# A change to a kernel

A Trainium2 kernel in raw Bass. Each change is traced through the code before it is run; then its result is given, and at the end why.

## The inputs

From the reference program:

~~~python
kernel_name = 'mk_xattn_ffn_d1_seqx_r4_0ca18f'
~~~

The reference program's inputs, by name, type and shape:

~~~text
x: float32 [16, 128, 1024]
ctx_4096: float32 [16, 128, 1024]
L0_xattn_Wq: float32 [512, 128]
L0_xattn_Wk: float32 [512, 128]
L0_xattn_Wv: float32 [512, 128]
L0_xattn_Wo: float32 [128, 512]
L0_xattn_bo: float32 [128]
L0_xattn_g: float32 [1, 128, 1]
L0_ffn_Wq: float32 [64, 1024]
L0_ffn_Wr: float32 [48, 64]
L0_ffn_aux_keys: float32 [256, 64]
L0_ffn_aux_values: float32 [256, 1024]
L0_ffn_Wvd: float32 [64, 1024]
L0_ffn_Wvu: float32 [1024, 64]
L0_ffn_Wu1: float32 [256, 1024]
L0_ffn_bu1: float32 [256]
L0_ffn_Wu2: float32 [1, 256]
L0_ffn_bu2: float32 [1]
L0_ffn_gate_w1: float32 []
L0_ffn_gate_bias: float32 []
L0_ffn_log_rel: float32 [256]
~~~

## The kernel

This version passes the check below. Parts that the changes do not touch are left out, as marked.

~~~python
import concourse.bass as bass
from concourse import mybir
from contextlib import ExitStack
F32 = mybir.dt.float32
F32R = mybir.dt.float32r
ALU = mybir.AluOpType
ACT = mybir.ActivationFunctionType
AX = mybir.AxisListType.X
P = 128
B = 16
C = 128
N = 1024
H, DH = 8, 64
HD = H * DH
T = HD // P
J = N // P
HALF = N // 2
PAIR = 2 * H
EARLY = 8
YB = 4
BY_VECTOR = 4
BLK = 32
QUAD = P // BLK
MOVED = 16 * QUAD * QUAD
BY_BLOCKS = (0, 1)
BY_PE = tuple(i for i in range(4) if i not in BY_BLOCKS)
OUT_ORDER = BY_PE + BY_BLOCKS
RESIDUAL_BY_VECTOR = B - 3
LN_EPS = 1e-5
NORM_FLOOR = 1e-24
BOT, RDIM, NSLOT, TOPK, VB = 64, 48, 256, 8, 64
UH = N // 4
UQ = UH + BOT
NEG = -3.0e38
TAU_LOW, TAU_HIGH, EARLY_EXIT = 0.5, 2.0, 0.05
def wait(engine, sem, value):
    if value > 0:
        engine.wait_ge(sem, value)
def place(h):
    return (h % 2) * (H // 2) + h // 2
def turned_by_pe(b, i):
    return len(BY_PE) * b + sum(t <= i for t in BY_PE)
def attention_ffn_kernel(nc, x, ctx_rows, ctx_cols, WqT_raw, WkT_raw, Wv_rows, WoT_rows, bo_row, g_col, Wuq_cols,
# ... lines 44 to 46 left out
    with ctx:
        def sb(name, shape, dt=F32, scope=ctx):
            return scope.enter_context(nc.sbuf_tensor(name, shape, dt))
        def sem(name):
            return ctx.enter_context(nc.semaphore(name))
        X = sb("x_all", [P, B, N])
# ... lines 53 to 55 left out
        mv2 = sb("mv2", [P, B, 2])
        rstd2 = sb("rstd2", [P, B, 1])
        nb2 = sb("nb2", [P, B, 1])
        one_rstd2 = sb("one_rstd2", [P, B, 1])
        VV = sb("VV", [P, NSLOT // P, P])
        scoreB = sb("scoreB", [P, 2 * NSLOT])
        q_hd = sb("q_hd", [P, 4, N])
        qs_sb = sb("qs_sb", [P, 2, N])
        qt = sb("qt", [P, len(BY_BLOCKS), N])
        junk = sb("junk", [P, 4, C])
        mt_sb = sb("mt_sb", [P, 2, T, C])
        o_sb = sb("o_sb", [P, 2, J, C])
        xn = sb("xn", [P, N])
        bo_bc = sb("bo_bc", [P, C])
        g_in = sb("g_in", [P, 1])
        gs = sb("gs", [P, 1])
        qm = sb("qm", [P, PAIR])
        qsum = sb("qsum", [P, PAIR])
        qrec = sb("qrec", [P, 2, PAIR])
        nkm = sb("nkm", [P, T])
        ksum = sb("ksum", [P, 2, T])
        krec = sb("krec", [P, T])
        l2 = sb("l2", [P, J])
        rn = sb("rn", [P, J])
        st1 = sb("st1", [P, 12])
        st2 = sb("st2", [P, 12])
        mv1 = sb("mv1", [P, B, 2])
        osum = sb("osum", [P, 2])
        nm2 = sb("nm2", [P, 2])
        ssq = sb("ssq", [P, 1])
        ve = sb("ve", [P, 1])
        ve2 = sb("ve2", [P, 1])
        l2c = sb("l2c", [P, J])
        rstd = sb("rstd", [P, 1])
        nb = sb("nb", [P, 1])
        mr = sb("mr", [P, 1])
        mr2 = sb("mr2", [P, 1])
        att = ExitStack()
        ctx_in = sb("ctx_in", [P, N], scope=att)
        ctx_hi = sb("ctx_hi", [P, 2, N], F32R, att)
        ctx_lo = sb("ctx_lo", [P, 2, N], F32R, att)
        WkT = [sb(f"WkT{s}", [P, HD], F32R, att) for s in ("_hi", "_lo")]
        ek = sb("ek", [P, 2, N], scope=att)
        kt = sb("kt", [P, T, N], scope=att)
        xn_hi = sb("xn_hi", [P, 2, N], F32R, att)
        xn_lo = sb("xn_lo", [P, 2, N], F32R, att)
# ... lines 102 to 105 left out
        U = sb("U", [P, H, C], scope=att)
        att.close()
        q_turned = nc.dram_tensor("q_turned", (2, P, QUAD, T * P), F32, kind="Internal").ap()
# ... lines 109 to 159 left out
        def ps(name, shape):
            return ctx.enter_context(nc.psum_tensor(name, shape, F32))
# ... lines 162 to 167 left out
        def k_psum(b, i):
            return q_slot if b == 0 and i % 2 else k_slot
        def unit_psum(b):
            return gm if b < EARLY else turn[:, b % 2 * HALF:(b % 2 + 1) * HALF]
        def early_step(b, i):
            return 4 * (b - B - 1) + i
# ... lines 174 to 176 left out
        def score_psum(b):
            return k_slot[:, b * HALF:(b + 1) * HALF] if b < 2 else small[b % 2]
        def query_psum(b):
            return q_slot[:, b % 2 * HALF:b % 2 * HALF + P] if b >= B - 2 else small[b % 2][:, 0:P]
        def queries(b):
            if b == B:
                return range(B - 2, B)
            return range(2 * (b - EARLY - 1), 2 * (b - EARLY))
        def last_parts(b):
            return [slice(0, HALF), slice(HALF, N)] if b == B - 1 else [slice(0, N)]
        logtotal_psum = gm[:, HALF - 1:HALF]
        k_weights_in = sem("k_weights_in")
        q_weights_in = sem("q_weights_in")
        head_weights_in = sem("head_weights_in")
        ident_in = sem("ident_in")
        side_in = sem("side_in")
        values_in = sem("values_in")
        table_in = sem("table_in")
        log_rel_in = sem("log_rel_in")
        x_in = [sem(f"x_in{k}") for k in range(2)]
        ctx_loaded = sem("ctx_loaded")
        ctxT_in = [sem(f"ctxT_in{k}") for k in range(2)]
        wuq_in = sem("wuq_in")
        ffn_in = sem("ffn_in")
        wvu_in = sem("wvu_in")
        out_stored = [sem(f"out_stored{k}") for k in range(YB)]
        consts = sem("consts")
        k_weights = sem("k_weights")
        q_weights = sem("q_weights")
        gs_done = sem("gs_done")
        u_prod = sem("u_prod")
        u_done = sem("u_done")
        vv_prod = sem("vv_prod")
        vv_copied = sem("vv_copied")
        rk_prod = sem("rk_prod")
        rk_copied = sem("rk_copied")
        b1_prod = sem("b1_prod")
        score_ready = sem("score_ready")
        score_zeros = sem("score_zeros")
        x_stats = sem("x_stats")
        x_mv = sem("x_mv")
        x_ve = sem("x_ve")
        x_rstd = sem("x_rstd")
        x_mr = sem("x_mr")
        x_nb = sem("x_nb")
        x_norm = sem("x_norm")
        x_hi = sem("x_hi")
        x_split = sem("x_split")
        ctx_hi_done = sem("ctx_hi_done")
        ctx_lo_done = sem("ctx_lo_done")
# ... lines 227 to 235 left out
        m_prod = sem("m_prod")
        mt_copied = sem("mt_copied")
        mt_biased = sem("mt_biased")
        q_prod = sem("q_prod")
# ... lines 240 to 257 left out
        l2_sum = sem("l2_sum")
# ... lines 259 to 316 left out
        PERIODS = B + 3
        TABLES, FFN_DMAS = 3, 5
        def has(b):
            return 0 <= b < B
        def moved(b):
            return MOVED * b - MOVED // 2 if b else 0
        @block.sync
        def _(sp):
            def load_ctx(b):
                wait(sp, ctx_hi_done, b)
                wait(sp, ctx_lo_done, b)
                sp.dma_start(ctx_in[:, :], ctx_rows[b]).then_inc(ctx_loaded, 16)
            def load_ctxT(b):
                wait(sp, g_prod, 2 * (b - 1))
                sp.dma_start(ctxT[:, b % 2, :, :], ctx_cols[b]).then_inc(ctxT_in[b % 2], 16)
            def load_x(b):
                sp.dma_start(X[:, b, :], x[b]).then_inc(x_in[b % 2], 16)
            def move_k(b, half):
                sp.wait_ge(k_T, 4 * b + 2 * half + 2)
                wait(sp, g_prod, 2 * (b - 1) + half + 1)
                for q in range(QUAD):
                    for a in range(QUAD // 2 if b == 0 else QUAD):
                        sp.dma_start(ekT[q * BLK:(q + 1) * BLK, 2 * half:2 * half + 2, a, :],
                                     kt[a * BLK:(a + 1) * BLK, 2 * half:2 * half + 2,
                                        q * J * BLK:(q + 1) * J * BLK]).then_inc(k_moved[half], 16)
            def q_out(b):
                sp.wait_ge(q_blocks, 2 * b + 2)
                wait(sp, q_back, 16 * QUAD * (b - 1))
                sp.dma_start(q_turned[b % 2].rearrange("p q x -> p (q x)"),
                             qt[:, :, :].rearrange("p i x -> p (i x)")).then_inc(q_written, 16)
            def q_in(b):
                if b == 0:
                    sp.wait_ge(k_weights, 2)
                    sp.wait_ge(q_weights, 2)
                    sp.wait_ge(u_prod, 1)
                sp.wait_ge(q_written, 16 * (b + 1))
                wait(sp, o_prod, 4 * b)
                for q in range(QUAD):
                    sp.dma_start(q_hd[q * BLK:(q + 1) * BLK, 0:2, :].rearrange("r i (a x) -> r (i a) x", a=2),
                                 q_turned[b % 2, :, q, :].rearrange("(a r) x -> r a x", a=QUAD)).then_inc(q_back, 16)
            def ffn_tables():
                for half in range(2):
                    sp.wait_ge(k_moved[half], moved(B))
                sp.dma_start(bu1[:, :], bu1_row.broadcast_to([P, UH])).then_inc(ffn_in, 16)
                sp.wait_ge(q_prod, 4 * B)
                sp.wait_ge(g_prod, 2 * B)
                sp.wait_ge(m_prod, B)
                for src, dst in ((Wu2_row.broadcast_to([P, UH]), Wu2[:, :]),
                                 (bu2_row.broadcast_to([P, 1]), bu2[:, :]),
# ... lines 366 to 374 left out
            sp.dma_start(WoT_in, WoT_rows).then_inc(head_weights_in, 16)
            load_ctxT(0)
            load_ctx(1)
            load_x(1)
            sp.dma_start(ident[:, :], identity).then_inc(ident_in, 16)
            sp.dma_start(bo_bc[:, :], bo_row.broadcast_to([P, C])).then_inc(side_in, 16)
            sp.dma_start(g_in[:, :], g_col).then_inc(side_in, 16)
            load_ctxT(1)
            for b in range(B + 1):
                if 2 <= b + 1 < B:
                    load_x(b + 1)
                if has(b):
                    move_k(b, 0)
                if has(b - 1):
                    q_out(b - 1)
                if 2 <= b < B:
                    load_ctxT(b)
                if 2 <= b + 2 < B:
                    load_ctx(b + 2)
                if has(b - 1):
                    q_in(b - 1)
                if has(b):
                    move_k(b, 1)
                else:
                    ffn_tables()
            for b in range(B - BY_VECTOR):
# ... lines 401 to 411 left out
        def _(pe):
            def product(dst, lhs, rhs):
                nc.tensor.matmul(dst, lhs[0], rhs[0], start=True, stop=False)
                nc.tensor.matmul(dst, lhs[1], rhs[0], start=False, stop=False)
                return nc.tensor.matmul(dst, lhs[0], rhs[1], start=False, stop=True)
            def k_tile(b, i):
                pe.wait_ge(ctx_lo_done, b + 1)
                wait(pe, k_exp, 4 * b + i - (4 * b + i <= 4))
                for n in range(2):
                    cols = slice(n * HALF, (n + 1) * HALF)
                    last = product(k_psum(b, i)[:, cols], [w[:, i * P:(i + 1) * P] for w in WkT],
                                   [ctx_hi[:, b % 2, cols], ctx_lo[:, b % 2, cols]])
                last.then_inc(k_prod, 1)
            def q_pair(b, i):
                pe.wait_ge(x_split, b + 1)
                wait(pe, q_sub, 4 * b + i)
                for n in range(2):
                    rows = slice((2 * i + n) * P, (2 * i + n + 1) * P)
                    last = product(q_slot[:, n * HALF:(n + 1) * HALF],
                                   [xn_hi[:, b % 2, rows], xn_lo[:, b % 2, rows]], [w[:, :] for w in WqT])
                last.then_inc(q_prod, 1)
            def q_turn(b, i):
                pe.wait_ge(q_mul, 4 * b + i + 1)
                for t in range(T):
                    for n in range(2):
                        last = nc.tensor.transpose(turn[:, (2 * t + n) * P:(2 * t + n + 1) * P],
                                                   qs_sb[:, i % 2, n * HALF + t * P:n * HALF + (t + 1) * P],
                                                   ident[:, :])
                last.then_inc(q_T, 1)
# ... lines 441 to 454 left out
            def m_product(b):
                pe.wait_ge(g_copied, b + 1)
                for h in range(H):
                    r = DH * (h % 2)
                    last = nc.tensor.matmul(gm[r:r + DH, (h // 2) * C:(h // 2 + 1) * C],
                                            g_sb[:, h * DH:(h + 1) * DH], U[:, place(h), :], start=True, stop=True)
                last.then_inc(m_prod, 1)
# ... lines 462 to 482 left out
            def o_turn(b):
                pe.wait_ge(o_scaled, b + 1)
                for j in range(J):
                    if j // 2 in BY_BLOCKS:
                        cols = turn[:, 0:QUAD * P].rearrange("p (m a x) -> p a m x", m=QUAD, a=QUAD)[:, j, :, :]
                    else:
                        cols = turn[:, j * P:(j + 1) * P]
                    last = nc.tensor.transpose(cols, o_sb[:, b % 2, j, :], ident[:, :])
                last.then_inc(o_T, 1)
            def head_products():
                pe.wait_ge(head_weights_in, 16 * 2)
                for h in range(H):
                    r = DH * (h % 2)
                    last = nc.tensor.matmul(turn[:, place(h) * C:(place(h) + 1) * C], Wv_in[r:r + DH, h // 2, :],
                                            WoT_in[r:r + DH, h // 2, :], start=True, stop=True)
                last.then_inc(u_prod, 1)
            def value_products(s):
                pe.wait_ge(values_in, 16 * 2)
                for j in range(J):
                    last = nc.tensor.matmul(ob[:, s * VB:(s + 1) * VB], valuesT[:, j, s * P:(s + 1) * P],
                                            WvdT[:, j, :], start=(j == 0), stop=(j == J - 1))
                last.then_inc(vv_prod, 1)
            def router_product():
                pe.wait_ge(table_in, 16 * TABLES)
                nc.tensor.matmul(ob[0:RDIM, NSLOT:2 * NSLOT], WrT, keysT, start=True, stop=True).then_inc(rk_prod, 1)
            def score_product():
                pe.wait_ge(vv_copied, 1)
                pe.wait_ge(rk_copied, 1)
                nc.tensor.matmul(ob[0:BOT, 0:NSLOT], Wr_in, rkT, start=True, stop=True).then_inc(b1_prod, 1)
            def h_transpose(b, k):
                pe.wait_ge(h_done, b + 1)
                wait(pe, hT_hi_done, b - 1)
                wait(pe, hT_lo_done, b - 1)
                for j in range(J):
                    last = nc.tensor.transpose(slot[k][:, j * P:(j + 1) * P], hbuf[:, k, j * P:(j + 1) * P],
                                               ident[:, :])
                last.then_inc(h_T, 1)
# ... lines 520 to 531 left out
            def query_transpose(b, k):
                pe.wait_ge(rows_copied, max(b, EARLY - 1) + 1)
                wait(pe, query_done, b - 1)
                nc.tensor.transpose(query_psum(b), q_rows[:, b, :], ident[:, :]).then_inc(rows_T, 1)
            def score(b):
                pe.wait_ge(query_done, b + 1)
                if b >= 4:
                    pe.wait_ge(masked, b - 1)
                nc.tensor.matmul(score_psum(b), query[:, b, :], scoreB[:, :], start=True, stop=True).then_inc(scores, 1)
# ... lines 541 to 577 left out
            def take_turn(user, b, i=0):
                if used:
                    copied, n = used.pop()
                    pe.wait_ge(copied, n)
                if user is q_turn:
                    used.append((q_copied, turned_by_pe(b, i)))
                elif b < RESIDUAL_BY_VECTOR:
                    used.append((o_back, b + 1))
                else:
                    used.append((x1_done, b + 1))
# ... lines 588 to 634 left out
            def w_transpose(b, k):
                pe.wait_ge(w_done, b + 1)
                wait(pe, wT_copied, b)
                for s in range(NSLOT // P):
                    last = nc.tensor.transpose(w_psum[:, s * C:(s + 1) * C], w_sb[:, k, s * P:(s + 1) * P],
                                               ident[:, :])
                last.then_inc(w_T, 1)
            def z_product(b, k):
                pe.wait_ge(wT_copied, b + 1)
                wait(pe, z_split, b)
                for s in range(NSLOT // P):
                    last = nc.tensor.matmul(z_psum, VV[:, s, :], wT[:, k, s, :], start=(s == 0),
                                            stop=(s == NSLOT // P - 1))
                last.then_inc(z_prod, 1)
# ... lines 649 to 672 left out
                    w_transpose(i - 1, (i - 1) % 2)
                if has(i - 3):
                    f_product(i - 3, (i - 3) % 2)
        @block.scalar
        def _(act):
            def ctx_high(b):
                act.wait_ge(ctx_loaded, 16 * (b + 1))
                wait(act, k_prod, 4 * (b - 1))
                nc.scalar.copy(ctx_hi[:, b % 2, :], ctx_in[:, :]).then_inc(ctx_hi_done, 1)
            def x_layernorm(b):
                act.wait_ge(x_rstd, b + 1)
                act.wait_ge(x_nb, b + 1)
                wait(act, x_split, b)
                nc.scalar.activation(xn[:, :], X[:, b, :], ACT.Identity, bias=nb[:, :],
                                     scale=rstd[:, :]).then_inc(x_norm, 1)
            def x_high(b):
                act.wait_ge(x_norm, b + 1)
                wait(act, q_prod, 4 * (b - 1))
                nc.scalar.copy(xn_hi[:, b % 2, :], xn[:, :]).then_inc(x_hi, 1)
            def k_exponential(b, i):
                act.wait_ge(k_max, 4 * b + i + 1)
                wait(act, k_T, 4 * b + i - 1)
                wait(act, krec_done, b - 1)
                nc.scalar.activation(ek[:, i % 2, :], k_psum(b, i)[:, :], ACT.Exp, bias=nkm[:, i:i + 1],
                                     accum_out=ksum[:, b % 2, i:i + 1]).then_inc(k_exp, 1)
            def g_copy(b):
                act.wait_ge(g_prod, 2 * (b + 1))
                wait(act, m_prod, b)
                nc.scalar.copy(g_sb[:, :], gm[:, :]).then_inc(g_copied, 1)
            def q_exponential(b, i):
                act.wait_ge(q_sub, 4 * b + i + 1)
                nc.scalar.activation(qs_sb[:, i % 2, :], qs_sb[:, i % 2, :], ACT.Exp).then_inc(q_exp, 1)
            def q_copy(b, i):
                act.wait_ge(q_T, turned_by_pe(b, i))
                wait(act, o_prod, 4 * (b - 1) + OUT_ORDER.index(i) + 1)
                nc.scalar.copy(q_hd[:, i, :], turn[:, :]).then_inc(q_copied, 1)
            def o_copy(b, half):
                act.wait_ge(o_prod, 4 * b + 2 * (half + 1))
                wait(act, x1_done, b - 1)
                if half == 0:
                    wait(act, ssq_done, min(b - 1, RESIDUAL_BY_VECTOR))
                wait(act, l2_sum, 2 * b)
                first = 2 * OUT_ORDER[2 * half]
                nc.scalar.copy(o_sb[:, b % 2, first:first + 4, :],
                               ob[:, :].rearrange("p (j c) -> p j c", c=C)).then_inc(o_copied, 1)
            def o_square(b, half):
                act.wait_ge(o_copied, 2 * b + half + 1)
                wait(act, rn_pow, b)
                wait(act, l2_sum, 2 * b + half)
                first = 2 * OUT_ORDER[2 * half]
                for j in range(first, first + 4):
                    last = nc.scalar.activation(junk[:, j % 4, :], o_sb[:, b % 2, j, :], ACT.Square,
                                                accum_out=l2[:, j:j + 1])
                last.then_inc(l2_sum, 1)
            def o_scale(b):
                act.wait_ge(o_T, b + 1)
                act.wait_ge(gs_done, 1)
                wait(act, nm2_done, b - 1)
                nc.scalar.activation(o_sb[:, b % 2, :, :].rearrange("p j c -> p (j c)"), turn[:, :], ACT.Copy,
                                     scale=gs[:, :], accum_out=osum[:, b % 2:b % 2 + 1]).then_inc(o_back, 1)
            def square_sum(b):
                act.wait_ge(x1_done, b + 1)
                act.wait_ge(nm2_done, b + 1)
                wait(act, ve2_done, b)
                nc.scalar.activation(o_sb[:, b % 2, :, :].rearrange("p j c -> p (j c)"), X[:, b, :], ACT.Square,
                                     bias=nm2[:, b % 2:b % 2 + 1], accum_out=ssq[:, :]).then_inc(ssq_done, 1)
            def mt_scale(b):
                act.wait_ge(m_prod, b + 1)
                act.wait_ge(krec_done, b + 1)
                wait(act, o_prod, 4 * (b - 1))
                for t in range(T):
                    last = nc.scalar.mul(mt_sb[:, b % 2, t, :], gm[:, t * C:(t + 1) * C], krec[:, t:t + 1])
                last.then_inc(mt_copied, 1)
            def h_scale(b, k):
                act.wait_ge(nb2_done, b + 1)
                wait(act, h_T, b - 1)
                nc.scalar.activation(hbuf[:, k, :], X[:, b, :], ACT.Identity, bias=nb2[:, b, :],
                                     scale=rstd2[:, b, :]).then_inc(h_done, 1)
            def hT_high(b, k):
                act.wait_ge(h_T, b + 1)
                wait(act, units_prod, b - 1)
                nc.scalar.copy(hT[0][:, k, :, :], slot[k][:, :].rearrange("p (j c) -> p j c", j=J)).then_inc(hT_hi_done, 1)
            def unit_gelu(b, k):
                act.wait_ge(units_biased, b + 1)
                nc.scalar.activation(units[:, k, :], units[:, k, :], ACT.Gelu_apprx_tanh).then_inc(gelu_done, 1)
            def unit_sum(b, k):
                act.wait_ge(gelu_weighted, b + 1)
                nc.scalar.activation(units[:, k, :], units[:, k, :], ACT.Identity,
                                     accum_out=learned[:, b, :]).then_inc(learned_done, 1)
            def hidden_step(b):
                if b + 1 < B:
                    hT_high(b + 1, (b + 1) % 2)
                if has(b - 1):
                    unit_gelu(b - 1, (b - 1) % 2)
                if b + 2 < B:
                    h_scale(b + 2, b % 2)
                if b == EARLY + 3:
                    act.wait_ge(varh_step, 2)
                    nc.scalar.activation(logv[:, :], varh[:, :], ACT.Ln, bias=ones[:, 0:1]).then_inc(logv_done, 1)
                if 0 < b < B:
                    unit_sum(b - 1, (b - 1) % 2)
# ... lines 774 to 786 left out
            for b in range(PERIODS):
                p, o, e = b - 1, b - 2, b - 3
                for i in range(4):
                    if i == 0 and has(o):
                        mt_scale(o)
                    if i == 0 and has(e):
                        o_copy(e, 1)
                    if i == 2 and has(o):
                        o_copy(o, 0)
                    if b == B + 1 and i == 0:
                        act.wait_ge(q_prod, 4 * B)
                        act.wait_ge(m_prod, B)
                        hT_high(0, 0)
                        h_scale(1, 1)
                    qb, qi = (p, i - 1) if i else (o, 3)
                    if has(qb):
                        q_exponential(qb, qi)
                    qb, qi = (p, i - 2) if i >= 2 else (o, i + 2)
                    if has(qb) and qi in BY_PE:
                        q_copy(qb, qi)
                    if 0 < b < B:
                        k_exponential(b, i)
                    if i == 1 and 0 < b and has(b + 1):
                        ctx_high(b + 1)
                    if i == 0 and has(e):
                        o_square(e, 1)
                    if i == 3 and has(o):
                        o_square(o, 0)
                    if i == 3 and 0 <= e < RESIDUAL_BY_VECTOR:
                        o_scale(e)
                    if i == 1 and 0 < b < B:
                        x_layernorm(b)
                    if i == 1 and 0 <= e - 1 < RESIDUAL_BY_VECTOR:
                        square_sum(e - 1)
                    if i == 2:
                        if has(p):
                            g_copy(p)
                        if 0 < b < B:
                            x_high(b)
                    if b == 1 and i == 0:
                        act.wait_ge(u_prod, 1)
                        nc.scalar.mul(U[:, :, :].rearrange("p h c -> p (h c)"), turn[:, :],
                                      float(DH) ** -0.5).then_inc(u_done, 1)
                    if b == 1 and i == 1:
                        act.wait_ge(vv_prod, NSLOT // P)
                        act.wait_ge(rk_prod, 1)
                        nc.scalar.copy(VV[:, :, :].rearrange("p s (r d) -> p s r d", d=VB),
                                       ob[:, 0:2 * VB].rearrange("p (s d) -> p s d", d=VB).unsqueeze(2).broadcast_to(
                                           [P, NSLOT // P, P // VB, VB])).then_inc(vv_copied, 1)
# ... lines 836 to 859 left out
            def softmax_exp(b, k):
                act.wait_ge(logits_ready, b + 1)
                wait(act, w_T, b - 1)
                nc.scalar.activation(w_sb[:, k, :], logits[:, k, :], ACT.Exp, bias=nlmax[:, k:k + 1],
                                     accum_out=wsum[:, b, :]).then_inc(w_done, 1)
            def wT_copy(b, k):
                act.wait_ge(w_T, b + 1)
                wait(act, z_prod, b - 1)
                nc.scalar.copy(wT[:, k, :, :].rearrange("p s c -> p (s c)"), w_psum).then_inc(wT_copied, 1)
            def zT_copy(b, k):
                act.wait_ge(z_prod, b + 1)
                wait(act, f_prod, b - 1)
                nc.scalar.copy(zT[:, k, :], z_psum).then_inc(z_copied, 1)
            def f_scale(b, k):
                act.wait_ge(oscale_done, b // 2 + 1)
                act.wait_ge(f_prod, b + 1)
                wait(act, out_stored[b % YB], 16 * (b // YB))
                nc.scalar.mul(y_out[:, b % YB, :], slot[k][:, :], oscale[:, b, :]).then_inc(f_scaled, 1)
# ... lines 878 to 893 left out
                    zT_copy(i - 2, i % 2)
                if has(i - 1):
                    wT_copy(i - 1, (i - 1) % 2)
        @block.gpsimd
        def _(pool):
            def ctx_low(b):
                pool.wait_ge(ctx_hi_done, b + 1)
                nc.gpsimd.tensor_tensor(ctx_lo[:, b % 2, :], ctx_in[:, :], ctx_hi[:, b % 2, :].bitcast(F32),
                                        ALU.subtract).then_inc(ctx_lo_done, 1)
            def rstd_pow(b):
                pool.wait_ge(x_mv, b + 1)
                wait(pool, x_norm, b)
                nc.gpsimd.tensor_scalar(ve[:, :], mv1[:, b, 1:2], LN_EPS, None, ALU.add).then_inc(x_ve, 1)
                pool.wait_ge(x_ve, b + 1)
                nc.gpsimd.tensor_tensor(rstd[:, :], ve[:, :], half_neg[:, 0:1], ALU.pow).then_inc(x_rstd, 1)
                if b > 0:
                    pool.wait_ge(x_rstd, b + 1)
                    nc.gpsimd.tensor_tensor(mr[:, :], mv1[:, b, 0:1], rstd[:, :], ALU.mult).then_inc(x_mr, 1)
                    pool.wait_ge(x_mr, b)
                    nc.gpsimd.tensor_scalar(nb[:, :], mr[:, :], -1.0, None, ALU.mult).then_inc(x_nb, 1)
            def x_low(b):
                pool.wait_ge(x_hi, b + 1)
                nc.gpsimd.tensor_tensor(xn_lo[:, b % 2, :], xn[:, :], xn_hi[:, b % 2, :].bitcast(F32),
                                        ALU.subtract).then_inc(x_split, 1)
            def q_scale(b, i):
                pool.wait_ge(q_rec, 4 * b + i + 1)
                e = qs_sb[:, i % 2, :].rearrange("p (m d) -> p m d", d=DH)
                nc.gpsimd.tensor_tensor(e, e, qrec[:, i % 2, :].unsqueeze(2).broadcast_to([P, PAIR, DH]),
                                        ALU.mult).then_inc(q_mul, 1)
            def mt_bias(b):
                pool.wait_ge(mt_copied, b + 1)
                pool.wait_ge(bo_halved, 1)
                nc.gpsimd.tensor_tensor(mt_sb[:, b % 2, 0, :], mt_sb[:, b % 2, 0, :], bo_bc[:, :],
                                        ALU.add).then_inc(mt_biased, 1)
            def norm_scale(b):
                pool.wait_ge(l2_sum, 2 * (b + 1))
                nc.gpsimd.tensor_scalar(l2c[:, :], l2[:, :], NORM_FLOOR, None, ALU.max).then_inc(l2_clamped, 1)
                pool.wait_ge(l2_clamped, b + 1)
                nc.gpsimd.tensor_tensor(rn[:, :], l2c[:, :], half_neg[:, 0:J], ALU.pow).then_inc(rn_pow, 1)
                pool.wait_ge(rn_pow, b + 1)
                nc.gpsimd.tensor_tensor(o_sb[:, b % 2, :, :], o_sb[:, b % 2, :, :],
                                        rn[:, :].unsqueeze(2).broadcast_to([P, J, C]), ALU.mult).then_inc(o_scaled, 1)
            def residual(b):
                pool.wait_ge(o_back, b + 1)
                nc.gpsimd.tensor_tensor(X[:, b, :], X[:, b, :], o_sb[:, b % 2, :, :].rearrange("p j c -> p (j c)"),
                                        ALU.add).then_inc(x1_done, 1)
                nc.gpsimd.tensor_scalar(mv2[:, b, 0:1], osum[:, b % 2:b % 2 + 1], 1.0 / N, mv1[:, b, 0:1], ALU.mult,
                                        ALU.add).then_inc(mean2_done, 1)
                pool.wait_ge(mean2_done, b + 1)
                wait(pool, ssq_done, b - 1)
                nc.gpsimd.tensor_scalar(nm2[:, b % 2:b % 2 + 1], mv2[:, b, 0:1], -1.0, None,
                                        ALU.mult).then_inc(nm2_done, 1)
            def rstd2_pow(b):
                if b < RESIDUAL_BY_VECTOR:
                    pool.wait_ge(ssq_done, b + 1)
                    nc.gpsimd.tensor_scalar(mv2[:, b, 1:2], ssq[:, :], 1.0 / N, None, ALU.mult).then_inc(mv2_done, 1)
                pool.wait_ge(mv2_done, b + 1)
                nc.gpsimd.tensor_scalar(ve2[:, :], mv2[:, b, 1:2], LN_EPS, None, ALU.add).then_inc(ve2_done, 1)
                pool.wait_ge(ve2_done, b + 1)
                nc.gpsimd.tensor_tensor(rstd2[:, b, :], ve2[:, :], half_neg[:, 0:1], ALU.pow).then_inc(rstd2_done, 1)
                pool.wait_ge(rstd2_done, b + 1)
                nc.gpsimd.tensor_tensor(mr2[:, :], mv2[:, b, 0:1], rstd2[:, b, :], ALU.mult).then_inc(mr2_done, 1)
                pool.wait_ge(mr2_done, b + 1)
                nc.gpsimd.tensor_scalar(nb2[:, b, :], mr2[:, :], -1.0, None, ALU.mult).then_inc(nb2_done, 1)
                nc.gpsimd.tensor_scalar(one_rstd2[:, b, :], rstd2[:, b, :], 1.0, None, ALU.add).then_inc(one_rstd2_done, 1)
            def hidden_sum(b):
                pool.wait_ge(h_done, b + 1)
                pool.wait_ge(nb2_done, b + 1)
                pool.wait_ge(one_rstd2_done, b + 1)
                nc.gpsimd.tensor_scalar(X[:, b, :], X[:, b, :], one_rstd2[:, b, :], nb2[:, b, :], ALU.mult,
                                        ALU.add).then_inc(y_done, 1)
            nc.gpsimd.memset(half_neg[:, :], -0.5).then_inc(consts, 1)
            nc.gpsimd.memset(ones[:, :], 1.0).then_inc(consts, 1)
# ... lines 967 to 969 left out
            def move_k(half):
                pool.wait_ge(k_T, 2 * half + 2)
                for q in range(QUAD):
                    for a in range(QUAD // 2, QUAD):
                        nc.gpsimd.dma_start(ekT[q * BLK:(q + 1) * BLK, 2 * half:2 * half + 2, a, :],
                                            kt[a * BLK:(a + 1) * BLK, 2 * half:2 * half + 2,
                                               q * J * BLK:(q + 1) * J * BLK]).then_inc(k_moved_first[half], 16)
# ... lines 977 to 986 left out
            for n in range(2):
                nc.gpsimd.dma_start(scoreB[BOT:BOT + 1, n * NSLOT:(n + 1) * NSLOT], log_rel_row).then_inc(log_rel_in, 16)
            for b in range(PERIODS):
                p, o, e = b - 1, b - 2, b - 3
                for i in range(4):
                    if i == 0 and has(o):
                        mt_bias(o)
                    if i == 0 and 0 <= e - 1 < RESIDUAL_BY_VECTOR:
                        residual(e - 1)
                    if i == 3 and 0 < b < B:
                        x_low(b)
                    if early_step(b, i) == 0:
                        hidden_sum(0)
                    qb, qi = (p, i - 1) if i else (o, 3)
                    if has(qb):
                        q_scale(qb, qi)
                    if i == 0 and 0 < b < B:
                        rstd_pow(b)
                    if i == 0 and has(e - 1) and e - 1 >= RESIDUAL_BY_VECTOR:
# ... lines 1006 to 1019 left out
            def output_scale(b):
                pool.wait_ge(wrec_done, b // 2 + 1)
                pool.wait_ge(gate_done, 1)
                nc.gpsimd.tensor_tensor(oscale[:, b:b + 2, :], wrec[:, b:b + 2, :], gate[:, b:b + 2, :],
                                        ALU.mult).then_inc(oscale_done, 1)
            for b in range(EARLY, B):
                hidden_sum(b)
# ... lines 1027 to 1031 left out
            for b in range(B - BY_VECTOR):
                if b % 2 == 0:
                    output_scale(b + 2)
                pool.wait_ge(f_scaled, b + 1)
                pool.wait_ge(y_done, b + 1)
                nc.gpsimd.tensor_tensor(y_out[:, b % YB, :], y_out[:, b % YB, :], X[:, b, :],
                                        ALU.add).then_inc(y_ready, 1)
            output_scale(B - 2)
        @block.vector
        def _(dve):
            V = nc.vector
            def x_statistics(b):
                dve.wait_ge(x_in[b % 2], 16 * (b // 2 + 1))
                for s in range(2):
                    V.bn_stats(st1[:, 6 * s:6 * s + 6], X[:, b, s * HALF:(s + 1) * HALF]).then_inc(x_stats, 1)
                dve.wait_ge(x_stats, 2 * (b + 1))
                wait(dve, x_nb, b)
                wait(dve, x_rstd, b)
                V.bn_aggr(mv1[:, b, :], st1[:, :]).then_inc(x_mv, 1)
            def x_bias():
                dve.wait_ge(x_rstd, 1)
                V.scalar_tensor_tensor(nb[:, :], mv1[:, 0, 0:1], -1.0, rstd[:, :], ALU.mult,
                                       ALU.mult).then_inc(x_nb, 1)
            def k_maximum(b, i):
                dve.wait_ge(k_prod, 4 * b + i + 1)
                V.tensor_reduce(nkm[:, i:i + 1], k_psum(b, i)[:, :], AX, ALU.max, negate=True).then_inc(k_max, 1)
            def k_turn(b, i):
                dve.wait_ge(k_exp, 4 * b + i + 1)
                wait(dve, k_moved[i // 2], moved(b))
                if b == 1:
                    dve.wait_ge(k_moved_first[i // 2], MOVED // 2)
                V.transpose(kt[:, i, :], ek[:, i % 2, :]).then_inc(k_T, 1)
            def k_scale(b):
                dve.wait_ge(k_exp, 4 * (b + 1))
                wait(dve, mt_copied, b)
                V.reciprocal(krec[:, :], ksum[:, b % 2, :]).then_inc(krec_done, 1)
            def q_shift(b, i):
                n = 4 * b + i
                q = q_slot[:, :].rearrange("p (m d) -> p m d", d=DH)
                dve.wait_ge(q_prod, n + 1)
                wait(dve, q_sub, n)
                V.tensor_reduce(qm[:, :], q, AX, ALU.max).then_inc(q_max, 1)
# ... lines 1074 to 1080 left out
            def q_reciprocal(b, i):
                n = 4 * b + i
                dve.wait_ge(q_exp, n + 1)
                wait(dve, q_rec, n)
                V.tensor_reduce(qsum[:, :], qs_sb[:, i % 2, :].rearrange("p (m d) -> p m d", d=DH), AX,
                                ALU.add).then_inc(q_sum, 1)
                dve.wait_ge(q_sum, n + 1)
                wait(dve, q_mul, n - 1)
                V.reciprocal(qrec[:, i % 2, :], qsum[:, :]).then_inc(q_rec, 1)
            def q_block_turn(b, i):
                n = BY_BLOCKS.index(i)
                dve.wait_ge(q_mul, 4 * b + i + 1)
                wait(dve, q_written, 16 * b)
                turned = qt[:, :, :].rearrange("p i x -> p (i x)").rearrange("p (q t i n x) -> p i n t q x", q=QUAD, t=T,
                                                                             i=2, n=2)
                V.transpose(turned[:, n, :, :, :, :],
                            qs_sb[:, i % 2, :].rearrange("p (n t q x) -> p n t q x", n=2, t=T,
                                                         q=QUAD)).then_inc(q_blocks, 1)
            def residual(b):
                dve.wait_ge(o_T, b + 1)
                dve.wait_ge(x1_done, b)
                V.scalar_tensor_tensor(X[:, b, :], turn[:, :], gs[:, :], X[:, b, :], ALU.mult,
                                       ALU.add).then_inc(x1_done, 1)
            def statistics(b):
                dve.wait_ge(x1_done, b + 1)
                wait(dve, mv2_done, b)
                for s in range(2):
                    V.bn_stats(st2[:, 6 * s:6 * s + 6], X[:, b, s * HALF:(s + 1) * HALF]).then_inc(stats2, 1)
                dve.wait_ge(stats2, 2 * (b - RESIDUAL_BY_VECTOR + 1))
                V.bn_aggr(mv2[:, b, :], st2[:, :]).then_inc(mv2_done, 1)
            def hT_low(b, k):
                dve.wait_ge(hT_hi_done, b + 1)
                wait(dve, units_prod, b - 1)
                V.tensor_tensor(hT[1][:, k, :, :], slot[k][:, :].rearrange("p (j c) -> p j c", j=J),
                                hT[0][:, k, :, :].bitcast(F32), ALU.subtract).then_inc(hT_lo_done, 1)
            def unit_bias(b, k):
                dve.wait_ge(units_prod, b + 1)
                wait(dve, learned_done, b - 1)
                V.tensor_tensor(units[:, k, :], unit_psum(b)[:, 0:UH], bu1[:, :], ALU.add).then_inc(units_biased, 1)
            def query_rows(b):
                V.tensor_copy(q_rows[:, b, 0:BOT], unit_psum(b)[:, UH:UQ]).then_inc(rows_copied, 1)
            def query_copy(b, k):
                dve.wait_ge(rows_T, b + 1)
                V.tensor_copy(query[:, b, :], query_psum(b)).then_inc(query_done, 1)
            def unit_weights(b, k):
                dve.wait_ge(gelu_done, b + 1)
                V.tensor_tensor(units[:, k, :], units[:, k, :], Wu2[:, :], ALU.mult).then_inc(gelu_weighted, 1)
            def log_mean():
                dve.wait_ge(logtotal, 1)
                V.tensor_scalar(logmean[:, :], logtotal_psum, 1.0 / (B * C), 1e-6, ALU.mult, ALU.add).then_inc(normv_step, 1)
                dve.wait_ge(normv_step, 1)
                V.reciprocal(logrec[:, :], logmean[:, :]).then_inc(normv_step, 1)
                dve.wait_ge(normv_step, 2)
                V.tensor_scalar(varh[:, :], logv[:, :], logrec[:, :], 0.5, ALU.mult, ALU.mult).then_inc(normv_step, 1)
                dve.wait_ge(normv_step, 3)
                V.tensor_scalar_add(normv[:, :], varh[:, :], 1.25).then_inc(normv_step, 1)
            def gate_argument():
                dve.wait_ge(normv_step, 4)
                dve.wait_ge(gate_tanh, 1)
                V.scalar_tensor_tensor(gb[:, :], ga[:, :], 1.25, normv[:, :], ALU.mult, ALU.add).then_inc(gate_step, 1)
                dve.wait_ge(gate_step, 1)
                V.tensor_scalar(ga[:, :], gb[:, :], 0.0, 5.0, ALU.max, ALU.min).then_inc(gate_step, 1)
                dve.wait_ge(gate_step, 2)
                V.tensor_scalar(gb[:, :], ga[:, :], -TAU_LOW, 1.0 / (TAU_HIGH - TAU_LOW), ALU.add,
                                ALU.mult).then_inc(gate_step, 1)
                dve.wait_ge(gate_step, 3)
                V.tensor_scalar(ga[:, :], gb[:, :], 0.0, 1.0, ALU.max, ALU.min).then_inc(gate_arg, 1)
            def gate_value():
                dve.wait_ge(gate_tanh, 2)
                V.tensor_scalar(ga[:, :], gb[:, :], 0.5, 0.5, ALU.mult, ALU.add).then_inc(gate_step, 1)
                dve.wait_ge(gate_step, 4)
                V.scalar_tensor_tensor(gate[:, :, 0], ga[:, :], EARLY_EXIT, ga[:, :], ALU.is_ge,
                                       ALU.mult).then_inc(gate_done, 1)
            def top_max(b):
                dve.wait_ge(scores, b + 1)
                V.max(top8[:, b % 2, :], score_psum(b)[:, 0:NSLOT]).then_inc(top_step, 1)
            def top_replace(b):
                dve.wait_ge(top_step, 2 * b + 1)
                wait(dve, outside_done, b)
                V.match_replace(replaced[:, :], top8[:, b % 2, :], score_psum(b)[:, 0:NSLOT], NEG).then_inc(top_step, 1)
            def top_mask(b):
                dve.wait_ge(top_step, 2 * b + 2)
                wait(dve, masked, b)
                V.tensor_tensor(outside[:, :], replaced[:, :], score_psum(b)[:, 0:NSLOT],
                                ALU.is_equal).then_inc(outside_done, 1)
            def top_logits(b):
                dve.wait_ge(outside_done, b + 1)
                wait(dve, w_done, b - 1)
                V.scalar_tensor_tensor(logits[:, b % 2, :], outside[:, :], NEG, score_psum(b)[:, NSLOT:2 * NSLOT],
                                       ALU.mult, ALU.add).then_inc(masked, 1)
            def logit_max(b):
                dve.wait_ge(masked, b + 1)
                V.tensor_reduce(nlmax[:, b % 2:b % 2 + 1], logits[:, b % 2, :], AX, ALU.max,
                                negate=True).then_inc(logits_ready, 1)
            def weight_reciprocal(b):
                dve.wait_ge(w_done, b + 2)
                V.reciprocal(wrec[:, b:b + 2, :], wsum[:, b:b + 2, :]).then_inc(wrec_done, 1)
            def z_low(b, k):
                dve.wait_ge(z_copied, b + 1)
                V.tensor_tensor(zT[VB:P, k, :], z_psum[VB:P, :], zT[VB:P, k, :].bitcast(F32),
                                ALU.subtract).then_inc(z_split, 1)
            def finish(b, k):
                dve.wait_ge(oscale_done, b // 2 + 1)
                dve.wait_ge(f_prod, b + 1)
                dve.wait_ge(y_done, b + 1)
                wait(dve, out_stored[b % YB], 16 * (b // YB))
                for cols in last_parts(b):
                    V.scalar_tensor_tensor(y_out[:, b % YB, cols], slot[k][:, cols], oscale[:, b, :], X[:, b, cols],
                                           ALU.mult, ALU.add).then_inc(y_last, 1)
            def hidden_step(b):
                if b == 0:
# ... lines 1192 to 1221 left out
            def weights_low(weights, raw, done):
                dve.wait_ge(done, 1)
                V.tensor_tensor(weights[1][:, :], raw, weights[0][:, :].bitcast(F32), ALU.subtract).then_inc(done, 1)
# ... lines 1225 to 1235 left out
            for b in range(PERIODS):
                p, o, e = b - 1, b - 2, b - 3
                for i in range(4):
                    kb, ki = (b, i - 1) if i else (p, 3)
                    if has(kb) and b > 0:
                        k_turn(kb, ki)
                    if b == B + 1 and i == 0:
                        hT_low(0, 0)
                    if 0 < b < B:
                        k_maximum(b, i)
                    qb, qi = (p, i - 1) if i else (o, 3)
                    if has(qb):
                        q_reciprocal(qb, qi)
                    if i == 0 and 0 < b < B:
                        x_statistics(b)
                    if i == 1:
                        if has(p):
                            k_scale(p)
                    qb, qi = (p, i - 2) if i >= 2 else (o, i + 2)
                    if has(qb) and qi in BY_BLOCKS:
                        q_block_turn(qb, qi)
                    if has(p):
                        q_shift(p, i)
                    if i == 2 and has(e) and e >= RESIDUAL_BY_VECTOR:
# ... lines 1260 to 1276 left out
            dve.wait_ge(rstd2_done, B)
            V.tensor_tensor(varh[:, :], mv2[:, :, 1], rstd2[:, :, 0], ALU.mult).then_inc(varh_step, 1)
            dve.wait_ge(varh_step, 1)
            V.tensor_tensor(varh[:, :], varh[:, :], rstd2[:, :, 0], ALU.mult).then_inc(varh_step, 1)
            for b in range(EARLY, B + 1):
                if b == EARLY + 1:
# ... lines 1283 to 1315 left out
INPUTS = ["x", "ctx_4096", "L0_xattn_Wq", "L0_xattn_Wk", "L0_xattn_Wv", "L0_xattn_Wo", "L0_xattn_bo", "L0_xattn_g",
# ... lines 1317 to 1321 left out
    def tiles(m):
        return m.reshape(-1, P, m.shape[1]).transpose(1, 0, 2)
    def row(name):
        return a[name].reshape(1, -1)
# ... lines 1326 to 1351 left out
def kernel(**inputs):
# ... lines 1353 to 1357 left out
    aps = {n: nc.dram_tensor(n, a.shape, mybir.dt.from_np(a.dtype), kind="ExternalInput").ap()
           for n, a in arrays.items()}
    out = nc.dram_tensor("out", (B, C, N), F32, kind="ExternalOutput").ap()
# ... lines 1361 to 1364 left out
~~~

## The check

Each version is built for the chip and then run in the instruction-level simulator with its race detector on. The run must end, and the outputs must be finite and agree with the reference within bounds. A version can fail by a data race, a semaphore race, a deadlock, NaN or inf, wrong values, a read of memory that it has not written, or a refusal by the build. The simulator fills memory that was never written with NaN and refuses most reads of bytes that still belong to an earlier tile. The race detector takes semaphore waits and drains, with what follows from them, as order. Queue order serves between TensorE's matmuls and transposes, except in the row-tile case below; on another engine it does not order a compute instruction's write after an earlier compute instruction's read, whatever the distance. It also counts as data races, when nothing orders them, two engines on one PSUM bank and 32-partition quadrant, reads included; two matmuls from different row tiles of one tiling mode into one bank and quadrant; and two Pool instructions in which different Q7 cores both read or both write the same 16 partitions, the cores being counted from each operand's start partition. A wait on an engine's compute instruction covers its earlier compute instructions. Most reads of SBUF or PSUM bytes last written under another tensor's name are refused, padding included.

## Change 1, to the kernel above

~~~diff
--- before.py
+++ after.py
@@ -62,7 +62,7 @@
         q_hd = sb("q_hd", [P, 4, N])
         qs_sb = sb("qs_sb", [P, 2, N])
         qt = sb("qt", [P, len(BY_BLOCKS), N])
-        junk = sb("junk", [P, 4, C])
+        junk = sb("junk", [P, J, C])
         mt_sb = sb("mt_sb", [P, 2, T, C])
         o_sb = sb("o_sb", [P, 2, J, C])
         xn = sb("xn", [P, N])
@@ -82,14 +82,9 @@
         mv1 = sb("mv1", [P, B, 2])
         osum = sb("osum", [P, 2])
         nm2 = sb("nm2", [P, 2])
-        ssq = sb("ssq", [P, 1])
-        ve = sb("ve", [P, 1])
-        ve2 = sb("ve2", [P, 1])
         l2c = sb("l2c", [P, J])
-        rstd = sb("rstd", [P, 1])
-        nb = sb("nb", [P, 1])
-        mr = sb("mr", [P, 1])
-        mr2 = sb("mr2", [P, 1])
+        singles = sb("singles", [P, 10])
+        ssq, ve, ve2, rstd, nb, mr, mr2, xsum, nm1, xsq = (singles[:, n:n + 1] for n in range(10))
         att = ExitStack()
         ctx_in = sb("ctx_in", [P, N], scope=att)
         ctx_hi = sb("ctx_hi", [P, 2, N], F32R, att)
@@ -193,7 +188,7 @@
         values_in = sem("values_in")
         table_in = sem("table_in")
         log_rel_in = sem("log_rel_in")
-        x_in = [sem(f"x_in{k}") for k in range(2)]
+        x_in = [sem(f"x_in{k}") for k in range(4)]
         ctx_loaded = sem("ctx_loaded")
         ctxT_in = [sem(f"ctxT_in{k}") for k in range(2)]
         wuq_in = sem("wuq_in")
@@ -214,6 +209,10 @@
         score_ready = sem("score_ready")
         score_zeros = sem("score_zeros")
         x_stats = sem("x_stats")
+        x_summed = sem("x_summed")
+        x_mean = sem("x_mean")
+        x_negated = sem("x_negated")
+        x_squared = sem("x_squared")
         x_mv = sem("x_mv")
         x_ve = sem("x_ve")
         x_rstd = sem("x_rstd")
@@ -330,7 +329,7 @@
                 wait(sp, g_prod, 2 * (b - 1))
                 sp.dma_start(ctxT[:, b % 2, :, :], ctx_cols[b]).then_inc(ctxT_in[b % 2], 16)
             def load_x(b):
-                sp.dma_start(X[:, b, :], x[b]).then_inc(x_in[b % 2], 16)
+                sp.dma_start(X[:, b, :], x[b]).then_inc(x_in[b % 4], 16)
             def move_k(b, half):
                 sp.wait_ge(k_T, 4 * b + 2 * half + 2)
                 wait(sp, g_prod, 2 * (b - 1) + half + 1)
@@ -381,14 +380,14 @@
             sp.dma_start(g_in[:, :], g_col).then_inc(side_in, 16)
             load_ctxT(1)
             for b in range(B + 1):
-                if 2 <= b + 1 < B:
-                    load_x(b + 1)
+                if 2 <= b + 2 < B:
+                    load_x(b + 2)
+                if 2 <= b < B:
+                    load_ctxT(b)
                 if has(b):
                     move_k(b, 0)
                 if has(b - 1):
                     q_out(b - 1)
-                if 2 <= b < B:
-                    load_ctxT(b)
                 if 2 <= b + 2 < B:
                     load_ctx(b + 2)
                 if has(b - 1):
@@ -679,6 +678,19 @@
                 act.wait_ge(ctx_loaded, 16 * (b + 1))
                 wait(act, k_prod, 4 * (b - 1))
                 nc.scalar.copy(ctx_hi[:, b % 2, :], ctx_in[:, :]).then_inc(ctx_hi_done, 1)
+            def x_sum(b):
+                act.wait_ge(x_in[b % 4], 16 * (b // 4 + 1))
+                wait(act, x_negated, b - 1)
+                wait(act, l2_sum, 2 * (b - 2))
+                nc.scalar.activation(junk[:, :, :].rearrange("p j c -> p (j c)"), X[:, b, :], ACT.Copy,
+                                     accum_out=xsum[:, :]).then_inc(x_summed, 1)
+            def x_square(b):
+                act.wait_ge(x_negated, b)
+                wait(act, x_ve, b)
+                wait(act, l2_sum, 2 * (b - 3) + 1)
+                act.wait_ge(x_summed, b)
+                nc.scalar.activation(junk[:, :, :].rearrange("p j c -> p (j c)"), X[:, b, :], ACT.Square, bias=nm1[:, :],
+                                     accum_out=xsq[:, :]).then_inc(x_squared, 1)
             def x_layernorm(b):
                 act.wait_ge(x_rstd, b + 1)
                 act.wait_ge(x_nb, b + 1)
@@ -719,9 +731,11 @@
                 act.wait_ge(o_copied, 2 * b + half + 1)
                 wait(act, rn_pow, b)
                 wait(act, l2_sum, 2 * b + half)
+                wait(act, x_summed, min(b + 3 - half, B - 1))
+                wait(act, x_squared, min(b + 2, B - 1))
                 first = 2 * OUT_ORDER[2 * half]
                 for j in range(first, first + 4):
-                    last = nc.scalar.activation(junk[:, j % 4, :], o_sb[:, b % 2, j, :], ACT.Square,
+                    last = nc.scalar.activation(junk[:, j, :], o_sb[:, b % 2, j, :], ACT.Square,
                                                 accum_out=l2[:, j:j + 1])
                 last.then_inc(l2_sum, 1)
             def o_scale(b):
@@ -793,17 +807,17 @@
                         o_copy(e, 1)
                     if i == 2 and has(o):
                         o_copy(o, 0)
-                    if b == B + 1 and i == 0:
-                        act.wait_ge(q_prod, 4 * B)
-                        act.wait_ge(m_prod, B)
-                        hT_high(0, 0)
-                        h_scale(1, 1)
                     qb, qi = (p, i - 1) if i else (o, 3)
                     if has(qb):
                         q_exponential(qb, qi)
                     qb, qi = (p, i - 2) if i >= 2 else (o, i + 2)
                     if has(qb) and qi in BY_PE:
                         q_copy(qb, qi)
+                    if b == B + 1 and i == 0:
+                        act.wait_ge(q_prod, 4 * B)
+                        act.wait_ge(m_prod, B)
+                        hT_high(0, 0)
+                        h_scale(1, 1)
                     if 0 < b < B:
                         k_exponential(b, i)
                     if i == 1 and 0 < b and has(b + 1):
@@ -823,6 +837,10 @@
                             g_copy(p)
                         if 0 < b < B:
                             x_high(b)
+                        if 0 < b + 1 < B:
+                            x_sum(b + 1)
+                    if i == 3 and 0 < b + 1 < B:
+                        x_square(b + 1)
                     if b == 1 and i == 0:
                         act.wait_ge(u_prod, 1)
                         nc.scalar.mul(U[:, :, :].rearrange("p h c -> p (h c)"), turn[:, :],
@@ -900,10 +918,20 @@
                 pool.wait_ge(ctx_hi_done, b + 1)
                 nc.gpsimd.tensor_tensor(ctx_lo[:, b % 2, :], ctx_in[:, :], ctx_hi[:, b % 2, :].bitcast(F32),
                                         ALU.subtract).then_inc(ctx_lo_done, 1)
+            def x_negate(b):
+                pool.wait_ge(x_summed, b)
+                nc.gpsimd.tensor_scalar(mv1[:, b, 0:1], xsum[:, :], 1.0 / N, None, ALU.mult).then_inc(x_mean, 1)
+                wait(pool, x_squared, b - 1)
+                pool.wait_ge(x_mean, b)
+                nc.gpsimd.tensor_scalar(nm1[:, :], mv1[:, b, 0:1], -1.0, None, ALU.mult).then_inc(x_negated, 1)
             def rstd_pow(b):
-                pool.wait_ge(x_mv, b + 1)
-                wait(pool, x_norm, b)
-                nc.gpsimd.tensor_scalar(ve[:, :], mv1[:, b, 1:2], LN_EPS, None, ALU.add).then_inc(x_ve, 1)
+                if b == 0:
+                    pool.wait_ge(x_mv, 1)
+                    nc.gpsimd.tensor_scalar(ve[:, :], mv1[:, 0, 1:2], LN_EPS, None, ALU.add).then_inc(x_ve, 1)
+                else:
+                    pool.wait_ge(x_squared, b)
+                    wait(pool, x_norm, b)
+                    nc.gpsimd.tensor_scalar(ve[:, :], xsq[:, :], 1.0 / N, LN_EPS, ALU.mult, ALU.add).then_inc(x_ve, 1)
                 pool.wait_ge(x_ve, b + 1)
                 nc.gpsimd.tensor_tensor(rstd[:, :], ve[:, :], half_neg[:, 0:1], ALU.pow).then_inc(x_rstd, 1)
                 if b > 0:
@@ -993,6 +1021,8 @@
                         mt_bias(o)
                     if i == 0 and 0 <= e - 1 < RESIDUAL_BY_VECTOR:
                         residual(e - 1)
+                    if i == 3 and 0 < b + 1 < B:
+                        x_negate(b + 1)
                     if i == 3 and 0 < b < B:
                         x_low(b)
                     if early_step(b, i) == 0:
@@ -1041,7 +1071,7 @@
         def _(dve):
             V = nc.vector
             def x_statistics(b):
-                dve.wait_ge(x_in[b % 2], 16 * (b // 2 + 1))
+                dve.wait_ge(x_in[b % 4], 16 * (b // 4 + 1))
                 for s in range(2):
                     V.bn_stats(st1[:, 6 * s:6 * s + 6], X[:, b, s * HALF:(s + 1) * HALF]).then_inc(x_stats, 1)
                 dve.wait_ge(x_stats, 2 * (b + 1))
@@ -1246,8 +1276,6 @@
                     qb, qi = (p, i - 1) if i else (o, 3)
                     if has(qb):
                         q_reciprocal(qb, qi)
-                    if i == 0 and 0 < b < B:
-                        x_statistics(b)
                     if i == 1:
                         if has(p):
                             k_scale(p)
~~~

### Trace

1. The diff, hunk by hunk.
 - `junk` grows from `[P, 4, C]` to `[P, J, C]`, 2048 to 4096 bytes per partition.
 - Seven `[P, 1]` tensors become columns of `singles`, with `xsum`, `nm1`, `xsq` added.
 - `x_in` grows from two to four semaphores, and `load_x` and `x_statistics` index it by `b % 4`.
 - New semaphores: `x_summed`, `x_mean`, `x_negated`, `x_squared`.
 - The sync queue loads x two ahead and issues `load_ctxT(b)` before `move_k(b, 0)`.
 - New ScalarE `x_sum`, `x_square`; `o_square` gets two waits and its own `junk` slices.
 - `hT_high(0, 0)` and `h_scale(1, 1)` move behind `q_exponential` and `q_copy` in period B + 1.
 - New Pool `x_negate`; `rstd_pow` reads `xsq` for b > 0.
 - The vector loop loses `x_statistics(b)` for b > 0.

2. Space and names. `junk` adds 2 KiB; `singles` takes 40 bytes in place of seven small tensors. Several tensors (among them those of lines 53 to 55 and 102 to 105) are not printed, so no total can be formed. The columns of `singles` are disjoint. Each new column has a writer before its reader: `xsum` from `x_sum`, `nm1` from `x_negate`, `xsq` from `x_square`. All are fp32 SBUF operands, which ScalarE and GpSimd may access.

3. Can `x_in[b % 4]` be met by the wrong load? `load_x(5)` is issued in sync trip 3, behind `move_k(2, 1)`, which waits `k_T >= 12`. That needs `k_exp` of b = 2, issued by ScalarE in period 2, and `x_sum(1)` with its wait on `x_in[1] >= 16` stands in period 0. Middle trip: `load_x(10)` in trip 8 follows `k_T >= 32`, hence ScalarE period 7, while `x_sum(6)` waited in period 5. Last: trip 13 loads 15. `x_in[0]` is first waited by `x_statistics(0)`, whose call lies in lines not printed. For the printed waits, the earlier load has landed and been waited for before the next load on the same semaphore starts.

4. Moved `load_ctxT(b)`: it waits `g_prod >= 2 * (b - 1)`. In trip 2 that is 2, the products of b = 0, whose block moves on the sync queue were issued in trip 0. `move_k(b, 0)`, now behind it, already waits `g_prod >= 2 * (b - 1) + 1`. So no new cycle comes from the move; the body of `g_part` is left out.

5. First trip of the new chain, period 0. ScalarE at i = 2 issues `x_sum(1)`: `x_in[1] >= 16`, and the other two waits are 0 and negative, so skipped by `if value > 0`. Pool at i = 3 runs `x_negate(1)`: `x_summed >= 1`, write `mv1[:, 1, 0:1]`, then `x_mean >= 1`, then `nm1`, giving `x_negated` = 1. ScalarE at i = 3 runs `x_square(1)`: `x_negated >= 1`, `x_ve >= 1` from `rstd_pow(0)`, `l2_sum` skipped, `x_summed >= 1`. This sets `x_squared` = 1 and serves `rstd_pow(1)` in period 1. The first trip completes.

6. Do the single-buffered columns race? `x_sum(b)` rewrites `xsum` after `x_negated >= b - 1`, which follows `x_mean`, the read. `x_negate(b)` rewrites `nm1` after `x_squared >= b - 1`. `x_square(b)` rewrites `xsq` after `x_ve >= b`, the read in `rstd_pow(b - 1)`. Each is covered by its wait.

7. `x_sum(b)` also overwrites `junk` after `x_square(b - 1)`. No wait in `x_sum` names `x_squared`, so is that write ordered? In period b - 1, at i = 1, `x_layernorm(b - 1)` waits `x_rstd >= b`; that increment follows `x_ve >= b`, which follows `pool.wait_ge(x_squared, b)` in `rstd_pow(b - 1)`, with its own argument, so `x_squared >= b - 1`. ScalarE has therefore already seen `x_square(b - 1)` finish.

8. Now `junk` against `o_square`, and the count of `l2_sum`. Its printed increments come only from `o_square`: one per half, two per batch. `norm_scale` confirms it with `2 * (b + 1)`, and `o_square` itself expects `2 * b + half`. In period t, `o_square(t - 3, 1)` is issued at i = 0 and `o_square(t - 2, 0)` at i = 3.

9. `x_square(b)` runs in period t = b - 1 at i = 3, behind `o_square(t - 2, 0)` = `o_square(b - 3, 0)` in the text. The count due is then 2(b - 3) + 1, exactly its `wait(act, l2_sum, 2 * (b - 3) + 1)`. That wait can be met.

10. Does the wait in `x_sum` have the same fit? `x_sum(b)` runs in period t = b - 1 at i = 2. The last square issued is `o_square(t - 3, 1)` = `o_square(b - 4, 1)`, leaving `l2_sum` at 2(b - 4) + 2 = 2(b - 3) at most. The line asks `wait(act, l2_sum, 2 * (b - 2))`, two more.

11. By hand. Period 1: `x_sum(2)` asks 0, skipped. Period 2: `x_sum(3)` asks 2. In period 2, e = -1, so `if i == 0 and has(e)` issues no square; o = 0, and `if i == 3 and has(o): o_square(o, 0)` comes at i = 3, behind this wait. `o_square(0, 1)` comes only in period 3. So `l2_sum` is 0 when ScalarE reaches the wait for 2, and both increments stand later on the same ScalarE queue. A middle trip agrees: period 8, `x_sum(9)` asks 14, while squares through `o_square(5, 1)` give 12.

12. Could another engine raise `l2_sum`? Any further increment would break the exact counts in `norm_scale`, `o_copy` and `o_square`: `norm_scale(0)` waits 2 for both halves of batch 0. The printed accounting leaves room for none. ScalarE's queue is strict FIFO by the Trainium skill's queue-depth account, so nothing behind the wait can overtake it.

13. Remaining places. `o_square(b, 1)` in period b + 3 asks `x_squared >= b + 2` although `x_square(b + 3)` was issued just before. That overlap on `junk` would need examination, but the first `o_square` is never reached. The moved `hT_high(0, 0)` and `h_scale(1, 1)` belong to period 17, also unreached. `rstd_pow(2)` can be served, since `x_square(2)` falls in period 1.

14. Weighing. Steps 3 to 7 show no race in periods 0 to 2. Steps 10 and 11 give a stop certain on every schedule: ScalarE in period 2 waits for `l2_sum` 2 while the increments stand behind it in its own program. The other engines then starve, TensorE on `k_exp`. The unseen space total is a lesser risk. The forecast is a deadlock at `x_sum(3)`.

Verdict before the run: it deadlocks (chance of passing: 3 in 100).

### Result

The version deadlocked.

~~~text
DeadlockException: Deadlock detected!
simulate(): machine quiescent with 21 timeline(s) still parked — deadlock:
  Core 0: ACT waits for an instruction of its own.
  Core 0: ACT is stuck at I-4602 (Activation, kernel.py:685): l2_sum (Sem183) is 0 and must be >= 2
~~~

## Trying a fix

Steps 10 and 11 found this fault: ACT stuck on `l2_sum` 0 against 2 is `x_sum(3)`, asking for its own later squares. The repair can ask for the last square issued before it, `o_square(b - 4, 1)`, whose count is `2 * (b - 3)`; this keeps the `junk` overwrite ordered.

~~~diff
--- before.py
+++ after.py
@@ -682,5 +682,5 @@
                 act.wait_ge(x_in[b % 4], 16 * (b // 4 + 1))
                 wait(act, x_negated, b - 1)
-                wait(act, l2_sum, 2 * (b - 2))
+                wait(act, l2_sum, 2 * (b - 3))
                 nc.scalar.activation(junk[:, :, :].rearrange("p j c -> p (j c)"), X[:, b, :], ACT.Copy,
                                      accum_out=xsum[:, :]).then_inc(x_summed, 1)
~~~

`x_sum(3)` now skips the wait, and `x_sum(4)` asks 2 after `o_square(0, 1)` at the start of period 3. Each `junk` overwrite stays covered: `o_square(b, 1)` waits on `o_copied` behind `x_square(b + 3)`. No space or count changes. The remaining risks are the moved `hT_high(0, 0)`, whose PE order is not printed, and unprinted users of the variance column of `mv1`. Chance of passing: 82 in 100.

The patched version passed the check.

The pass confirms that the lowered count removes the stop and that no second fault the check can see lay behind it, in the moved `hT_high(0, 0)` or elsewhere; the patched version was not run on a chip. The patch cures the fault: `x_sum` still waits for every square ahead of it, and nothing of the change is given up. `o_square(b, 1)` could name `x_square(b + 3)` directly, but needs no mending.

## Why change 1 failed

The deciding rule is that a wait placed ahead of its only increments in one in-order program can never be met. It comes from the code; the Trainium skill gives ScalarE's queue as strict FIFO. Before the change `o_square` was the only writer of `junk` in the printed lines, and its `wait(act, l2_sum, 2 * b + half)` named squares already issued. A chip would hang too, by that rule; not run.

The trace in hindsight. The forecast was right, and steps 10 and 11 decided it. The message settles step 12's doubt about another incrementer before that point. Steps 12 and 4 leaned partly on left-out lines, and step 4 said so for `g_part`. Step 13 left open the `junk` overlap between `x_square(b + 3)` and `o_square(b, 1)`, which asks only `x_squared >= b + 2`. The patched version keeps those lines and passes: `o_square(b, 1)` also waits `o_copied >= 2 * b + 2`, raised by `o_copy(b, 1)`, which ScalarE issues behind `x_square(b + 3)`, and a wait on an engine's compute instruction covers its earlier compute instructions.

To carry over. When a change adds a semaphore wait to an engine whose own later instructions raise that semaphore, lay out that engine's program by period and compare each wait's value with the increments issued ahead of it, together with any that another engine can make without getting past that wait, starting at the first trip where the value is positive.
